# A change to a kernel

A Trainium2 kernel in raw Bass. Each change is traced through the code before it is run; then its result is given, and at the end why.

## The inputs

From the reference program:

~~~python
kernel_name = 'mk_xattn_ffn_d2_seqx_r8_fd53e4'
~~~

The reference program's inputs, by name, type and shape:

~~~text
x: float32 [4, 256, 256]
ctx_1024: float32 [4, 256, 128]
fside_BxSx2_0: float32 [4, 256, 2]
L0_xattn_in_proj_w: float32 [256, 128]
L0_xattn_conv_w: float32 [256, 1, 4]
L0_xattn_conv_b: float32 [256]
L0_xattn_x_proj_w: float32 [40, 256]
L0_xattn_dt_proj_w: float32 [256, 8]
L0_xattn_dt_proj_b: float32 [256]
L0_xattn_A_log: float32 [256, 16]
L0_xattn_D: float32 [256]
L0_ffn_w_gate: float32 [8, 256]
L0_ffn_w1: float32 [8, 704, 256]
L0_ffn_w2: float32 [8, 256, 704]
L0_ffn_w3: float32 [8, 704, 256]
L1_xattn_Wq: float32 [256, 256]
L1_xattn_Wkv: float32 [128, 512]
L1_xattn_Wout: float32 [256, 256]
L1_xattn_bout: float32 [256]
L1_ffn_ln_w: float32 [256]
L1_ffn_ln_b: float32 [256]
L1_ffn_W1: float32 [1024, 256]
L1_ffn_b1: float32 [1024]
L1_ffn_W2: float32 [256, 1024]
L1_ffn_b2: float32 [256]
~~~

## The kernel

This version passes the check below. Parts that the changes do not touch are left out, as marked.

~~~python
from contextlib import ExitStack
from functools import partial
import numpy as np
import concourse.bass as bass
from concourse import mybir
P = 128
B, L, H = 4, 256, 256
T = B * L
NT = T // P
CTX = 128
DI, NST, DTR, TAPS = 256, 16, 8, 4
ND = DI // P
PADL = L + TAPS - 1
E, I = 8, 704
IC = I // 2
KI = (I + P - 1) // P
SLOT_TILES = (2 * T + E * (P - 1)) // P
NHEAD, HD = 32, 8
HPU = 4
UNITS = B * NHEAD // HPU
HS = 32
F = 4 * H
# ... lines 23 to 29 stand in the diff
I32, U32 = mybir.dt.int32, mybir.dt.uint32
ALU = mybir.AluOpType
ACT = mybir.ActivationFunctionType
AX = mybir.AxisListType
LOG1P = ((1.0093576, 1.1060659), (-0.08225361, 3.257479), (-1.4247395, 2.7021122), (-2.3216915, 0.43240824))
LOG1P_SCALE = 0.0052326242
def _columns(*sizes):
    at, out = 0, {}
# ... lines 38 to 41 left out
MIX, MIX_N = _columns(("in_proj", DI), ("x_proj", ND * (96 + DTR)), ("conv_w", ND * TAPS),
                      ("conv_b", ND), ("dt_b", ND), ("skip", ND), ("a_log", ND * NST))
CON, CON_N = _columns(("ident", P), ("lut", LUTN), ("lut_key", LUTN), ("expert_order", NT * E),
# ... lines 45 to 47 left out
ROUTE, ROUTE_N = _columns(("w_gate", 2 * E), ("pos", NT * 8), ("wkv", 2 * H))
FILLED = 3
# ... lines 50 to 58 stand in the diff
    def peeled(r):
        for s, stage in stages:
            if 0 <= r - s < count:
                stage(r - s, (r - s) % turn)
    for r in range(first):
        peeled(r)
    if loops:
        with eng.Fori(0, loops) as v:
            for j in range(turn):
                for s, stage in stages:
                    stage(v * turn + (first + j - s), (first + j - s) % turn)
    for r in range(first + turn * loops, count + late):
        peeled(r)
def unrolled(count, stages):
    for r in range(count + max(late for late, _ in stages)):
        for late, stage in stages:
            if 0 <= r - late < count:
                stage(r - late)
def build(nc, x, ctx_t, mix, dt_proj, route, w13, w2, late, ffn_w1, ffn_w2, con, con16, bc_select, ident_b, out,
# ... lines 78 to 80 left out
    with ExitStack() as ctx:
        def sb(name, shape, dt=F32):
# ... lines 83 to 85 left out
        ps = ctx.enter_context(nc.psum_tensor("ps", [P, 8, 512], F32))
        xa = sb("resid", [P, NT, H])
        zrow = sb("zeros", [P, H])
        xn = sb("normed", [P, NT, H])
        ctxt = sb("ctx_t", [P, T])
        mixp = sb("mix_params", [P, MIX_N])
        dtp = sb("dt_proj", [P, DI])
        routep = sb("route_params", [P, ROUTE_N])
        cons = sb("constants", [P, CON_N])
        cons16 = sb("constants16", [P, 3 * P], F16)
        identb = sb("ident_b", [P, P], BF16)
        w1q = sb("w1_quant_t", [P, 2, F], BF16)
        w2q = sb("w2_quant_t", [P, F // P, H], BF16)
        stats = sb("stats", [P, NT, 6])
        mv = sb("mean_var", [P, NT, 2])
        sd = sb("deviation", [P, NT])
        rs = sb("inv_deviation", [P, NT])
        gate_w = sb("gate_weights", [P, 2, NT])
        slots_i = sb("slots", [P, 2, NT], I32)
        tile_expert = sb("tile_expert", [P, SLOT_TILES + 1], I32)
        ang = sb("angles", [P, 2 * NT * 8])
        ang2 = sb("angles_reduced", [P, 2 * NT * 8])
        sin8 = sb("signed_sin", [P, NT * 8])
        rope_s = sb("rope_scratch", [P, H])
        W13E = 2 * 2 * I
        W2E = KI * H
        weights = sb("weights", [P, E * (W13E + W2E)])
        work = sb("work", [P, 8000])
        w13s = weights[:, 0:E * W13E].rearrange("p (e m k n) -> p e m k n", e=E, m=2, k=2)
        w13h = weights[:, 0:E * W13E].bitcast(F16).rearrange("p (e m k n two) -> p e m k n two", e=E, m=2, k=2, two=2)
        chunks = weights[:, 0:E * W13E].rearrange("p (i n) -> p i n", n=SPLIT)
        chunks_h = weights[:, 0:E * W13E].bitcast(F16).rearrange("p (i n two) -> p i n two", n=SPLIT, two=2)
        NSPLIT = E * W13E // SPLIT
        w2s = weights[:, E * W13E:].rearrange("p (e j n) -> p e j n", e=E, j=KI)
        class Carve:
            def __init__(self, base, at=0):
                self.base, self.at = base, at
            def __call__(self, n, dt=F32):
                words = n if dt in (F32, I32, U32) else (n + 1) // 2
                got = self.base[:, self.at:self.at + words]
                self.at += words
                assert self.at <= self.base.shape[1], (self.at, self.base.shape)
                return got if dt == F32 else got.bitcast(dt)
        def col(table, tensor, name, a=0, b=None):
            lo, hi = table[name]
            return tensor[:, lo + a:(hi if b is None else lo + b)]
        ident = col(CON, cons, "ident")
        ident16, before16, ones16 = (cons16[:, i * P:(i + 1) * P] for i in range(3))
        EARLY = 5
# ... lines 135 to 141 left out
        state = [c(T) for _ in range(4)]
        mixed_y = [c(T) for _ in range(ND)]
        acoef = c(ND * NST)
        c = Carve(work)
        crow = [c(T) for _ in range(2)]
        dtl = c(T)
        c2 = Carve(weights, EARLY * W13E + 16 * P)
        c2.at = EARLY * W13E + 16 * P + T // 2 + 3 * ND * T
# ... lines 150 to 153 left out
        sp_squares += [sp_abs, Carve(work, 4 * T)(ND * T).rearrange("p (d t) -> p d t", d=ND)]
        c3b = Carve(work, 3 * T)
# ... lines 156 to 163 stand in the diff
        zero_pad, proj_mm, proj_copied, conv_done, u_done = map(
            sem, ("zero_pad", "proj_mm", "proj_copied", "conv_done", "u_done"))
        xproj_mm, bc_top, dtl_copied, dt_mm, sp_parts, bc_split, dt_ready, a_ready = map(
            sem, ("xproj_mm", "bc_top", "dtl_copied", "dt_mm", "sp_parts", "bc_split", "dt_ready", "a_ready"))
        b_mm, c_mm, c_copied, decay_done, drive_done, scan_done, prod_done, y_mm = map(
            sem, ("b_mm", "c_mm", "c_copied", "decay_done", "drive_done", "scan_done", "prod_done", "y_mm"))
        gate_done, gated, yt_mm, mixed = map(sem, ("gate_done", "gated", "yt_mm", "mixed"))
        xnt_mm, xnt_copied, logit_mm, picked, rank_mm, slots_ready, scattered = map(
            sem, ("xnt_mm", "xnt_copied", "logit_mm", "picked", "rank_mm", "slots_ready", "scattered"))
        wt_mm, wt_copied, wquant = map(sem, ("wt_mm", "wt_copied", "wquant"))
        row_in = [sem(f"row_in{i}") for i in range(2)]
        row_out = [sem(f"row_out{i}") for i in range(2)]
        row_mm, rowt_copied, up_mm, silu_done, h_done, ht_mm, ht_copied, down_mm, down_copied = map(
# ... lines 177 to 180 left out
        stack_zero, v_copied, roped, cast_hi, stacked, q_mm, rope_tab, sin_done = map(
            sem, ("stack_zero", "v_copied", "roped", "cast_hi", "stacked", "q_mm", "rope_tab", "sin_done"))
        k_mm, v_mm, k_saved, v_saved, k_roped, rope_step, sin_signed, stack_ones = map(
            sem, ("k_mm", "v_mm", "k_saved", "v_saved", "k_roped", "rope_step", "sin_signed", "stack_ones"))
        q_raw, pq_step, stacked_late, vst_zero = map(sem, ("q_raw", "pq_step", "stacked_late", "vst_zero"))
        y_saved = sem("y_saved")
# ... lines 187 to 201 left out
        rt_lut = c(NT * LUTN)
        mask16 = c(NT * E, F16)
        small = [c(NT) for _ in range(6)]
        cum = c(4 * E)
# ... lines 206 to 234 stand in the diff
        late_end = c.at
        qst = c(UNITS * 2 * P, F16).rearrange("p (u t r) -> p u t r", u=UNITS, t=2)
        kst = c(UNITS * 2 * P, F16).rearrange("p (u t r) -> p u t r", u=UNITS, t=2)
        vst = c(UNITS * 2 * P).rearrange("p (u t r) -> p u t r", u=UNITS, t=2)
# ... lines 239 to 266 left out
        gqt = [c(F, BF16).rearrange("p (k t) -> p k t", k=F // P) for _ in range(2)]
# ... lines 268 to 280 stand in the diff
            return st.rearrange("p (b g) t (j r) -> p b g t j r", b=B, r=HS)[:, t // 2, :, t % 2]
        @block.sync
        def _(sp):
            sp.dma_start(ctxt[:], ctx_t).then_inc(in_mix, 16)
            sp.dma_start(mixp[:], mix).then_inc(in_mix, 16)
            sp.dma_start(dtp[96:96 + DTR, :], dt_proj).then_inc(in_mix, 16)
# ... lines 287 to 292 left out
            if upto >= 2:
                def load_w13(e, loaded=in_w13):
                    sp.dma_start(w13s[:, e].rearrange("p m k n -> p (m k n)"), w13[e]).then_inc(loaded, 16)
                def load_w2(e):
                    sp.dma_start(w2s[:, e].rearrange("p j n -> p (j n)"), w2[e]).then_inc(in_w2, 16)
                for e in range(EARLY):
                    load_w13(e)
                sp.wait_ge(zero_pad, 3)
# ... lines 301 to 324 stand in the diff
            if upto < 4:
                sp.wait_ge([None, mixed, combined, attn_done][upto], [None, B, NT, NT][upto])
                sp.dma_start(out.rearrange("(t p) h -> p t h", p=P), xa[:]).then_inc(out_done, 16)
                sp.wait_ge(out_done, 16)
            else:
# ... lines 330 to 333 left out
                sp.wait_ge(out_done, 16 * NT)
        @block.gpsimd
        def _(pool):
            nc.gpsimd.memset(xpad[:, :, :, 0:TAPS - 1], 0.0).then_inc(zero_pad, 1)
# ... lines 338 to 361 stand in the diff
                ins.then_inc(rope_step, 1)
                pool.wait_ge(rope_step, steps[0])
            pool.wait_ge(k_saved, NT // 2)
            pool.wait_ge(sin_signed, 1)
# ... lines 366 to 459 left out
        def _(pe):
# ... lines 461 to 484 left out
            def spread(k):
# ... lines 486 to 495 left out
                last.then_inc(c_mm, 1)
            def add_y(k):
# ... lines 498 to 516 stand in the diff
                for half in halves:
                    pe.wait_ge(ln_out, seen - (NT // 2 if half == 0 else 0))
                    for k in range(2):
                        for t in range(4):
# ... lines 521 to 527 stand in the diff
                for k in range(2):
# ... lines 529 to 534 left out
            for t in range(NT - 1):
                after = NT - 1 - t
                mm(ps[:, 1, (t + 1) * E:NT * E], ones16,
                   mask16[:, t * E:(t + 1) * E].unsqueeze(1).broadcast_to([P, after, E]),
                   start=False, stop=(t == NT - 2), skip_group_check=True)
# ... lines 540 to 571 stand in the diff
            def turn_rows(i, b):
                pe.wait_ge(row_in[b], (i // 2) * 16 + 16 if isinstance(i, int) else (i - b) * 8 + 16)
                need(pe, row_low, i)
                for k in range(2):
                    last = nc.tensor.transpose(ps[:, 6, k * P:(k + 1) * P], xg[b][:, k * P:(k + 1) * P], ident)
# ... lines 577 to 582 stand in the diff
                for m in range(2):
# ... lines 584 to 609 left out
                last.then_inc(down_mm, 1)
# ... lines 611 to 619 stand in the diff
                        last = mm(ps[:, 4 + g, (t % 2) * H:(t % 2 + 1) * H], xnt3[:, k, t * P:(t + 1) * P],
# ... lines 621 to 765 left out
        def _(act):
            A = nc.scalar.activation
            ln_tiles = [0]
            def deviation(first=0, last=NT):
                ln_tiles[0] += last - first
                act.wait_ge(ln_mv, ln_tiles[0])
                A(sd[:, first:last], mv[:, first:last, 1], ACT.Sqrt, bias=eps_t).then_inc(ln_sd, 1)
            eps_t = EPS
            deviation()
            for d in range(ND):
                act.wait_ge(proj_mm, d + 1)
                for h in range(2):
                    A(xpad[:, d, 2 * h:2 * h + 2, TAPS - 1:], ps[:, 2 * d + h, :].rearrange("p (b l) -> p b l", b=2),
                      ACT.Copy).then_inc(proj_copied, 1)
# ... lines 780 to 785 stand in the diff
            A(bcst[0:96, :], ps[0:96, 4:6, :], ACT.Copy).then_inc(bc_top, 1)
            A(acoef, col(MIX, mixp, "a_log"), ACT.Exp).then_inc(act_step, 1)
            act.wait_ge(act_step, 1)
            A(acoef, acoef, ACT.Copy, scale=-1.0).then_inc(a_ready, 1)
            for d in range(ND):
                act.wait_ge(dt_mm, d + 1)
                v = ps[:, 2 * d:2 * d + 2, :]
                bias = col(MIX, mixp, "dt_b", d, d + 1)
# ... lines 794 to 801 left out
            def decays(k):
                d, n = k // NST, k % NST
                if k == 0:
                    act.wait_ge(dt_ready, ND)
                need(act, scan_done, k - 3)
# ... lines 807 to 889 stand in the diff
                A(silu_h[b].rearrange("p (h n) -> p h n", h=2), ps[:, 0:2, 0:IC], ACT.Silu,
                  scale=1.0 / WSCALE).then_inc(silu_done, 1)
            def copy_ht(i, b):
                act.wait_ge(ht_mm, 2 * i + 1)
                need(act, down_mm, i - 1)
                A(ht[b][:, 0:3, :], ps[:, 4, 0:3 * P], ACT.Copy).then_inc(ht_copied, 1)
# ... lines 896 to 901 left out
            def cast_tile(st, src, second, t):
                dst = of_units(st, t)
                src = src.rearrange("p (g j r) -> p g j r", g=8, r=HD)
                A(dst[:, :, :, 0:8], src, ACT.Copy).then_inc(cast_hi, 1)
                A(dst[:, :, :, second:second + 8], src, ACT.Copy).then_inc(cast_hi, 1)
            act.wait_ge(down_mm, SLOT_TILES)
            A(vst.rearrange("p u t r -> p (u t) r"), ident.unsqueeze(1).broadcast_to([P, 2 * UNITS, P]), ACT.Copy,
              scale=0.0).then_inc(vst_zero, 1)
            act.wait_ge(stack_ones, 1)
# ... lines 911 to 928 stand in the diff
                act.wait_ge(roped, t + 1)
# ... lines 930 to 939 left out
            def exps(n, b, heads):
                need(act, pv_mm, n - 1)
                for j in heads:
                    act.wait_ge(s_mm, HPU * n + (j + 1))
                    A(pexp[b % 2][:, 2 * j * L:2 * (j + 1) * L], ps[:, 4 + j % 2, :], ACT.Exp,
                      scale=float(1.0 / np.sqrt(HD))).then_inc(exp_done, 1)
# ... lines 946 to 989 left out
        def _(dve):
            v = nc.vector
            chain = [0]
            def link(ins):
                chain[0] += 1
                ins.then_inc(ln_chain, 1)
                dve.wait_ge(ln_chain, chain[0])
            sums, rounds, outs = [0], [0], [0]
            def ln_sums(src, t):
                sums[0] += 1
                v.bn_stats(stats[:, t, :], src[:, t, :]).then_inc(ln_stats, 1)
            def ln_moments(tiles=range(NT)):
                rounds[0] += 1
# ... lines 1003 to 1014 stand in the diff
                                    ALU.mult).then_inc(ln_out, 1)
                if sums_too:
                    for i, t in enumerate(tiles):
                        dve.wait_ge(ln_out, outs[0] - len(tiles) + i + 1)
                        ln_sums(dst, t)
# ... lines 1020 to 1073 left out
            def save_y(d):
                dve.wait_ge(y_mm, (d + 1) * NST)
                v.scalar_tensor_tensor(out=mixed_y[d], in0=u[:, d, :], scalar=col(MIX, mixp, "skip", d, d + 1),
                                       in1=ps[:, 6:8, :].rearrange("p a n -> p (a n)"), op0=ALU.mult, op1=ALU.add) \
                    .then_inc(y_saved, 1)
            def first_y(k):
# ... lines 1080 to 1112 stand in the diff
                link(v.tensor_scalar(am, am, 2.0 ** -100, None, ALU.max))
                link(v.tensor_scalar(e2.bitcast(I32), am.bitcast(I32), 0x7F800000, None, ALU.bitwise_and))
                link(v.tensor_scalar(inv.bitcast(I32), e2.bitcast(I32), -1.0, float(0x7F000000 + (6 << 23)),
                                     ALU.mult, ALU.add))
                link(v.tensor_scalar(sc, e2, 1.0 / 64, None, ALU.mult))
            def mx_quant(dst, src, y, scr, nb):
                def blocks(a):
                    return a.rearrange("p (n k) -> p n k", k=BLK)
                mx_scales(scr, blocks(src))
                _, _, inv, sc = scr
                link(v.tensor_tensor(blocks(y), blocks(src), inv.unsqueeze(2).broadcast_to([P, nb, BLK]), ALU.mult))
                link(v.tensor_scalar(y, y, MAGIC, -MAGIC, ALU.add, ALU.add))
# ... lines 1125 to 1136 stand in the diff
                return a.rearrange("p (t e) -> p t e", t=NT)
            def over(a):
                return a.unsqueeze(2).broadcast_to([P, NT, E])
            m_, k2_, ev, den, rec_, _ = small
# ... lines 1141 to 1151 left out
            link(v.tensor_tensor(v3(oh2), v3(key2), over(m_), ALU.is_equal))
# ... lines 1153 to 1167 stand in the diff
            link(v.tensor_scalar(tiles, tiles, MAGIC, -MAGIC, ALU.add, ALU.add))
            link(v.tensor_tensor_scan(upto_, col(CON, cons, "ones"), tiles, 0.0, ALU.mult, ALU.add))
            link(v.tensor_tensor(before, upto_, tiles, ALU.subtract))
            link(v.scalar_tensor_tensor(out=v3(pe_), in0=before.unsqueeze(1).broadcast_to([P, NT, E]),
                                        scalar=float(P), in1=v3(ps[:, 1, 0:NT * E]), op0=ALU.mult, op1=ALU.add))
# ... lines 1173 to 1187 stand in the diff
            link(v.tensor_scalar(ang2[:], ang2[:], -MAGIC, None, ALU.add))
# ... lines 1189 to 1194 stand in the diff
                need(dve, ht_mm, 2 * i - 2)
# ... lines 1196 to 1198 left out
            def rest_of_rows(i, b):
# ... lines 1200 to 1214 stand in the diff
                v.memset(kst.rearrange("p u t (j r) -> p (u t j) r", r=HS)[:, :, 24:25], -1.0).then_inc(stack_ones, 1)
            def low_halves(st, src, t, seen, low):
                dst = of_units(st, t)
# ... lines 1218 to 1360 left out
    lut = np.floor(np.exp(key / 128.0) * 65536)
    freq = np.array([1.0, 1.0, 0.01, 0.01] * 2, np.float32)
    before = np.triu(np.ones((P, P)), 1)
# ... lines 1364 to 1399 left out
~~~

## The check

Each version is built for the chip and then run in the instruction-level simulator with its race detector on. The run must end, and the outputs must be finite and agree with the reference within bounds. A version can fail by a data race, a semaphore race, a deadlock, NaN or inf, wrong values, a read of memory that it has not written, or a refusal by the build. The simulator fills memory that was never written with NaN and refuses most reads of bytes that still belong to an earlier tile.

## Change 1, to the kernel above

~~~diff
--- before.py
+++ after.py
@@ -23,7 +23,8 @@
 BLK = 32
 LUTN = 129
 WSCALE = 256.0
-SPLIT = 1024
+SPLIT = 704
+SCANNED = 3
 EPS = 1e-5
 MAGIC = 12582912.0
 F32, BF16, F16 = mybir.dt.float32, mybir.dt.bfloat16, mybir.dt.float16
@@ -50,9 +51,9 @@
 def need(eng, sem, value):
     if not isinstance(value, int) or value > 0:
         eng.wait_ge(sem, value)
-def skewed(eng, count, stages, turn=2):
+def skewed(eng, count, stages, turn=2, peel=0):
     late = max(s for s, _ in stages)
-    first = late + late % 2 + turn
+    first = max(late + late % 2 + turn, peel)
     loops = (count - first) // turn
     if loops < 2:
         loops = 0
@@ -156,8 +157,10 @@
         rem = c3b(T)
         in_x, in_mix, in_misc, in_con, in_late, in_ffnw, out_done, zeroed = map(
             sem, ("in_x", "in_mix", "in_misc", "in_con", "in_late", "in_ffnw", "out_done", "zeroed"))
-        in_w13, in_w13_next, in_w2, w_scaled, w_hi, w_lo_dve, w_lo_pool, w_placed, row_low = map(
-            sem, ("in_w13", "in_w13_next", "in_w2", "w_scaled", "w_hi", "w_lo_dve", "w_lo_pool", "w_placed", "row_low"))
+        in_w13, in_w13_late, in_w2, w_scaled, w_hi, w_lo, w_placed, row_low = map(
+            sem, ("in_w13", "in_w13_late", "in_w2", "w_scaled", "w_hi", "w_lo", "w_placed", "row_low"))
+        last_prod, gated_first, gates_done, sqrt_ready, silu_ready = map(
+            sem, ("last_prod", "gated_first", "gates_done", "sqrt_ready", "silu_ready"))
         in_ffn2 = sem("in_ffn2")
         ln_stats, ln_mv, ln_sd, ln_out, ln_chain = map(sem, ("ln_stats", "ln_mv", "ln_sd", "ln_out", "ln_chain"))
         dve_step, act_step = sem("dve_step"), sem("act_step")
@@ -206,29 +209,30 @@
         texp = c((SLOT_TILES + 1) * E)
         xnt_at = c.at
         xnt = c(2 * T).rearrange("p (k t) -> p k t", k=2)
-        fwq = c(2 * T, BF16)
-        fw_scr = [c(64) for _ in range(4)]
         c = Carve(work, xnt_at)
         xg = [c(H) for _ in range(2)]
         xgt = [[c(2 * P, F16) for _ in range(2)] for _ in range(2)]
         silu_h = [c(I) for _ in range(2)]
         hbuf = [c(I) for _ in range(2)]
-        vraw = c(NT * H).rearrange("p (t h) -> p t h", t=NT)
+        fw_raw = c(2 * F)
+        c = Carve(dtp)
+        fw_scr = [c(64) for _ in range(4)]
         c = Carve(work)
         ht = [c(KI * P).rearrange("p (j s) -> p j s", j=KI) for _ in range(2)]
         yrow = [c(H) for _ in range(2)]
         assert c.at <= xnt_at
-        W2_LATE = 5
-        fw_raw = [weights[:, E * W13E + W2_LATE * W2E + m * 2048:E * W13E + W2_LATE * W2E + (m + 1) * 2048]
-                  for m in range(2)]
-        split_at = work.shape[1] - 5 * SPLIT // 2
-        c = Carve(work, split_at)
-        rounded = [c(SPLIT, F16) for _ in range(5)]
-        SPLIT_POOL = range(5, 16)
-        SPLIT_DVE = [i for i in range(NSPLIT) if i not in SPLIT_POOL]
-        PRE_FROM, PRE_EARLY, PRE_TO = SPLIT_POOL[0] * SPLIT, EARLY * W13E, (SPLIT_POOL[-1] + 1) * SPLIT
-        PRE = (PRE_EARLY - PRE_FROM) // NST
-        assert PRE * NST == PRE_EARLY - PRE_FROM and PRE_TO <= (EARLY + 1) * W13E
+        rounded = [Carve(work, 4 * T + 64 + b * SPLIT // 2)(SPLIT, F16) for b in range(5)]
+        rounded_late = Carve(mixp)(SPLIT, F16)
+        STEPS = ND * NST
+        PER = W13E // SPLIT
+        NSCAN = SCANNED * PER
+        assert PER * SPLIT == W13E
+        PIECES = [("scale", 0), ("round", 0)]
+        for i in range(1, NSCAN):
+            PIECES += [("scale", i), ("round", i), ("place", i - 1)]
+        PIECES.append(("place", NSCAN - 1))
+        PIECE_AT = [3 + p * 28 // len(PIECES) for p in range(len(PIECES))]
+        ROUND_AT = {i: PIECE_AT[p] for p, (what, i) in enumerate(PIECES) if what == "round"}
         c = Carve(weights)
         gat = [[c(H) for _ in range(2)] for _ in range(4)]
         late_s = c(LATE_N)
@@ -268,13 +272,13 @@
         fs = [[c(F // BLK) for _ in range(4)] for _ in range(2)]
         f2 = [c(H, BF16) for _ in range(2)]
         r4 = [c(H, BF16) for _ in range(2)]
-        STEPS = ND * NST
         def driven(k):
             return ps[:, 2 * (k % 2):2 * (k % 2) + 2, :]
         bank16 = [ps[:, b, :].bitcast(F16) for b in range(8)]
         bankb = [ps[:, b, :].bitcast(BF16) for b in range(8)]
         block = ctx.enter_context(nc.Block())
         QN = 2
+        QUANT_FROM = 9
         VB, KB = (6, 7, 0, 3), (1, 2, 4, 5)
         QD = 2
         def of_units(st, t):
@@ -301,24 +305,22 @@
                 sp.dma_start(routed.rearrange("(i p) h -> p i h", p=P),
                              zrow[:].unsqueeze(1).broadcast_to([P, SLOT_TILES, H])).then_inc(zeroed, 16)
                 sp.wait_ge(mixed, B)
-                sp.dma_start(fw_raw[0], ffn_w1).then_inc(in_ffnw, 16)
-                load_w13(EARLY, in_w13_next)
-                sp.dma_start(fw_raw[1], ffn_w2).then_inc(in_ffn2, 16)
-                for e in range(EARLY + 1, E):
-                    load_w13(e)
-                for e in range(W2_LATE):
+                for e in range(EARLY, E):
+                    load_w13(e, in_w13_late)
+                for e in range(E):
                     load_w2(e)
-                sp.wait_ge(wquant, QN)
-                for e in range(W2_LATE, E):
-                    load_w2(e)
+                sp.dma_start(fw_raw, ffn_w1).then_inc(in_ffnw, 16)
                 sp.wait_ge(scattered, 32 * NT)
                 def load_rows(i, b):
                     need(sp, row_mm, i - 1)
                     sp.dma_start(xg[b], routed[bass.ds(i * P, P), :]).then_inc(row_in[b], 16)
+                    if isinstance(i, int) and i == QUANT_FROM + 7:
+                        sp.wait_ge(wquant, 1)
+                        sp.dma_start(fw_raw, ffn_w2).then_inc(in_ffn2, 16)
                 def store_rows(i, b):
                     sp.wait_ge(down_copied, i + 1)
                     sp.dma_start(expert_out[bass.ds(i * P, P), :], yrow[b]).then_inc(row_out[b], 16)
-                skewed(sp, SLOT_TILES, [(0, load_rows), (3, store_rows)])
+                skewed(sp, SLOT_TILES, [(0, load_rows), (3, store_rows)], peel=QUANT_FROM + 8)
             if upto >= 3:
                 sp.wait_ge(down_mm, SLOT_TILES)
                 sp.dma_start(late_s, late).then_inc(in_late, 16)
@@ -338,24 +340,46 @@
             nc.gpsimd.memset(bcst, 0.0).then_inc(zero_pad, 1)
             nc.gpsimd.memset(zrow[:], 0.0).then_inc(zero_pad, 1)
             def times_c(k):
-                pool.wait_ge(c_copied, k + 1)
-                pool.wait_ge(scan_done, k + 1)
-                nc.gpsimd.tensor_tensor(state[k % 4], state[k % 4], crow[k % 2], ALU.mult).then_inc(prod_done, 1)
-            unrolled(STEPS, [(0, times_c)])
+                if k < STEPS - 1:
+                    pool.wait_ge(c_copied, k + 1)
+                    pool.wait_ge(scan_done, k + 1)
+                if k < STEPS - 1:
+                    nc.gpsimd.tensor_tensor(state[k % 4], state[k % 4], crow[k % 2], ALU.mult).then_inc(prod_done, 1)
+            def low_w(k):
+                for i in range(NSCAN):
+                    if ROUND_AT[i] == k:
+                        pool.wait_ge(w_hi, i + 1)
+                        nc.gpsimd.tensor_tensor(chunks_h[:, i, :, 1], chunks[:, i, :], rounded[i % 5], ALU.subtract) \
+                          .then_inc(w_lo, 1)
+            def gate_first(k):
+                if k == NST + 3:
+                    pool.wait_ge(y_saved, 1)
+                    pool.wait_ge(gate_done, 1)
+                    yb = mixed_y[0].rearrange("p (b l) -> p b l", b=B)
+                    nc.gpsimd.tensor_tensor(yb, yb, xn[:].rearrange("p (b e) l -> p b e l", e=ND)[:, :, 0, :],
+                                            ALU.mult).then_inc(gated_first, 1)
+            unrolled(STEPS, [(0, times_c), (0, low_w), (0, gate_first)])
             if upto < 2:
                 return
-            for i in SPLIT_POOL:
-                pool.wait_ge(w_hi, i + 1)
-                nc.gpsimd.tensor_tensor(chunks_h[:, i, :, 1], chunks[:, i, :], rounded[i % 5], ALU.subtract) \
-                  .then_inc(w_lo_pool, 1)
             pool.wait_ge(zeroed, 16)
-            pool.wait_ge(slots_ready, 1)
             pool.wait_ge(ln_out, 2 * NT)
-            for t in range(NT):
-                for s in range(2):
+            for s in range(2):
+                pool.wait_ge(slots_ready, s + 1)
+                for t in range(NT):
                     pool.indirect_dma_start(
                         routed, bass.IndirectOffsetOnAxis(ap=slots_i[:, s, t:t + 1].bitcast(U32), axis=0),
                         xn[:, t, :], None).then_inc(scattered, 16)
+            pool.wait_ge(gates_done, 1)
+            pool.wait_ge(y_saved, ND)
+            for i in range(NSCAN, NSPLIT):
+                pool.wait_ge(w_scaled, NSCAN + i // PER - SCANNED + 1)
+                nc.gpsimd.tensor_copy(rounded_late, chunks[:, i, :]).then_inc(w_hi, 1)
+                pool.wait_ge(w_hi, i + 1)
+                nc.gpsimd.tensor_tensor(chunks_h[:, i, :, 1], chunks[:, i, :], rounded_late, ALU.subtract) \
+                  .then_inc(w_lo, 1)
+                pool.wait_ge(w_lo, i + 1)
+                nc.gpsimd.tensor_copy(chunks_h[:, i, :, 0], rounded_late).then_inc(w_placed, 1)
+                pool.wait_ge(w_placed, i + 1)
             steps = [0]
             def rope_link(ins):
                 steps[0] += 1
@@ -498,19 +522,31 @@
                 n = k % NST
                 if k == NST:
                     pe.wait_ge(y_saved, 1)
-                pe.wait_ge(prod_done, k + 1)
+                if k < STEPS - 1:
+                    pe.wait_ge(prod_done, k + 1)
                 for h in range(2):
+                    if k == STEPS - 1:
+                        pe.wait_ge(last_prod, h + 1)
                     last = mm(ps[:, 6 + h, :], ident, state[k % 4][:, h * 512:(h + 1) * 512],
                               start=(n == 0), stop=(n == NST - 1))
                 last.then_inc(y_mm, 1)
             unrolled(STEPS, [(0, spread), (2, add_y)])
-            pe.wait_ge(gated, ND)
+            def turn_y(b, d):
+                for h in range(2):
+                    last = nc.tensor.transpose(ps[:, b, h * H + d * P:h * H + (d + 1) * P],
+                                               mixed_y[d][:, b * L + h * P:b * L + (h + 1) * P], ident)
+                return last
+            def hold_array(count):
+                for _ in range(count):
+                    mm(ps[:, 7, :], ident16, ident16.unsqueeze(1).broadcast_to([P, 4, P]), start=True, stop=True,
+                       skip_group_check=True)
+            pe.wait_ge(scan_done, STEPS)
+            pe.wait_ge(gated_first, 1)
             for b in range(B):
-                for h in range(2):
-                    for d in range(ND):
-                        last = nc.tensor.transpose(ps[:, b, h * H + d * P:h * H + (d + 1) * P],
-                                                   mixed_y[d][:, b * L + h * P:b * L + (h + 1) * P], ident)
-                last.then_inc(yt_mm, 1)
+                turn_y(b, 0)
+            pe.wait_ge(gated, 1)
+            for b in range(B):
+                turn_y(b, 1).then_inc(yt_mm, 1)
             if upto < 2:
                 return
             def transpose_normed(dst_banks, seen, halves=(0, 1)):
@@ -521,7 +557,9 @@
                             last = nc.tensor.transpose(ps[:, dst_banks + 2 * k + half, t * P:(t + 1) * P],
                                                        xn[:, half * 4 + t, k * P:(k + 1) * P], ident)
                         last.then_inc(xnt_mm, 1)
+            hold_array(8)
             pe.wait_ge(mixed, B)
+            hold_array(8)
             transpose_normed(4, 2 * NT)
             for t in range(NT):
                 pe.wait_ge(xnt_copied, 2 + t // 4 * 2)
@@ -540,32 +578,25 @@
             for t in range(NT):
                 last = mm(ps[:, 2, 0:E], ones16, mask16[:, t * E:(t + 1) * E], start=(t == 0), stop=(t == NT - 1))
             last.then_inc(rank_mm, 1)
-            def turn_weights(m):
-                pe.wait_ge(wquant, m + 1)
-                need(pe, wt_copied, 2 * m)
+            def turn_weights(m, bank):
                 for q in range(2):
                     for t in range(8):
-                        src = fwq[:, t * H + q * P:t * H + (q + 1) * P] if m == 0 else \
-                            fwq[:, q * F + t * P:q * F + (t + 1) * P]
-                        last = nc.tensor.transpose(bankb[4 + q][:, t * P:(t + 1) * P], src, identb[:])
+                        src = w1q[:, t // 4, (t % 4) * H + q * P:(t % 4) * H + (q + 1) * P] if m == 0 else \
+                            w2q[:, q * 4 + t // 2, (t % 2) * P:(t % 2 + 1) * P]
+                        last = nc.tensor.transpose(bankb[bank + q][:, t * P:(t + 1) * P], src, identb[:])
                     last.then_inc(wt_mm, 1)
             def project_ctx(g, bank, first, done):
                 for t in range(2 * g, 2 * g + 2):
                     last = mm(ps[:, bank, (t % 2) * H:(t % 2 + 1) * H], ctxt[:, t * P:(t + 1) * P],
                               col(ROUTE, routep, "wkv", first, first + H), start=True, stop=True)
                 last.then_inc(done, 1)
-            turn_weights(0)
+            pe.wait_ge(slots_ready, 1)
             for g in range(NT // 2):
-                project_ctx(g, VB[g], H, v_mm)
-            pe.wait_ge(slots_ready, 1)
-            project_ctx(0, KB[0], 0, k_mm)
-            project_ctx(1, KB[1], 0, k_mm)
-            turn_weights(1)
-            pe.wait_ge(wt_copied, 2 * QN)
-            project_ctx(2, KB[2], 0, k_mm)
-            project_ctx(3, KB[3], 0, k_mm)
+                project_ctx(g, KB[g], 0, k_mm)
+            pe.wait_ge(scattered, 32 * NT)
+            hold_array(12)
+            pe.wait_ge(slots_ready, 3)
             pe.wait_ge(k_saved, NT // 2)
-            pe.wait_ge(w_placed, NSPLIT)
             pe.wait_ge(in_w2, 16 * E)
             def expert_of(i):
                 return pe.value_load(tile_expert[0:1, bass.ds(i, 1)], min_val=0, max_val=E - 1)
@@ -577,6 +608,7 @@
                 last.then_inc(row_mm, 1)
             def up(i, b):
                 e = expert_of(i)
+                pe.wait_ge(w_placed, e * PER + PER)
                 pe.wait_ge(row_low, i + 1)
                 need(pe, h_done, i)
                 parts = ((0, 0), (0, 1), (1, 0))
@@ -611,9 +643,17 @@
             skewed(pe, SLOT_TILES, [(2, turn_h), (0, turn_rows), (1, up), (2, down)])
             if upto < 3:
                 return
+            for g in range(NT // 2):
+                project_ctx(g, g, H, v_mm)
+            pe.wait_ge(wquant, QN)
+            pe.wait_ge(down_copied, SLOT_TILES)
+            for m in range(QN):
+                turn_weights(m, 4 + 2 * m)
             pe.wait_ge(in_late, 16)
-            pe.wait_ge(down_copied, SLOT_TILES)
+            pe.wait_ge(v_copied, NT)
             def project_q(g):
+                if g == 0:
+                    pe.wait_ge(wt_copied, 2 * QN)
                 pe.wait_ge(xnt_copied, 6 + g // 2 * 2)
                 for t in range(2 * g, 2 * g + 2):
                     for k in range(2):
@@ -780,6 +820,8 @@
             for d in range(ND):
                 act.wait_ge(conv_done, d + 1)
                 A(u[:, d, :], conv[:, d, :], ACT.Silu, bias=col(MIX, mixp, "conv_b", d, d + 1)).then_inc(u_done, 1)
+            act.wait_ge(ln_out, NT)
+            A(xn[:], xn[:], ACT.Silu).then_inc(gate_done, 1)
             act.wait_ge(xproj_mm, 1)
             A(dtl[96:96 + DTR, :], ps[96:96 + DTR, 4:6, :], ACT.Copy).then_inc(dtl_copied, 1)
             act.wait_ge(zero_pad, 2)
@@ -807,83 +849,60 @@
                 A(decay[k % 4], dts[:, d, :], ACT.Exp, scale=acoef[:, n + d * NST:n + d * NST + 1]) \
                     .then_inc(decay_done, 1)
             def copy_c(k):
+                if k == STEPS - 1:
+                    return
                 act.wait_ge(c_mm, k + 1)
                 need(act, prod_done, k - 1)
                 A(crow[k % 2], ps[:, 4:6, :], ACT.Copy).then_inc(c_copied, 1)
-            def prescale(k):
-                if k == 0:
-                    act.wait_ge(in_w13, 16 * EARLY)
-                if k % ND == 0:
-                    words = weights[:, k // ND * PRE + PRE_FROM:(k // ND + 1) * PRE + PRE_FROM]
-                    A(words, words, ACT.Copy, scale=WSCALE).then_inc(w_scaled, 1)
-            unrolled(STEPS, [(0, decays), (0, copy_c), (0, prescale)] if upto >= 2 else [(0, decays), (0, copy_c)])
-            act.wait_ge(ln_out, NT)
-            A(xn[:], xn[:], ACT.Silu).then_inc(gate_done, 1)
+            def split_w(k):
+                for (what, i), at in zip(PIECES, PIECE_AT):
+                    if at != k:
+                        continue
+                    if what == "scale":
+                        if i == 0:
+                            act.wait_ge(in_w13, 16 * EARLY)
+                        A(chunks[:, i, :], chunks[:, i, :], ACT.Copy, scale=WSCALE).then_inc(w_scaled, 1)
+                    elif what == "round":
+                        act.wait_ge(w_scaled, i + 1)
+                        need(act, w_placed, i - 4)
+                        A(rounded[i % 5], chunks[:, i, :], ACT.Copy).then_inc(w_hi, 1)
+                    else:
+                        act.wait_ge(w_lo, i + 1)
+                        A(chunks_h[:, i, :, 0], rounded[i % 5], ACT.Copy).then_inc(w_placed, 1)
+            unrolled(STEPS, [(0, decays), (0, copy_c), (0, split_w)] if upto >= 2 else [(0, decays), (0, copy_c)])
             if upto < 2:
                 return
-            def round_w(i):
-                if (i + 1) * SPLIT <= (EARLY + 1) * W13E:
-                    act.wait_ge(in_w13, 16 * EARLY)
-                else:
-                    act.wait_ge(in_w13, 16 * (E - 1))
-                need(act, w_placed, i - 4)
-                if i in SPLIT_POOL:
-                    act.wait_ge(w_scaled, NST + int((i + 1) * SPLIT > PRE_EARLY))
-                A(rounded[i % 5], chunks[:, i, :], ACT.Copy, scale=1.0 if i in SPLIT_POOL else WSCALE) \
-                    .then_inc(w_hi, 1)
-            def place_w(first, last):
-                for i in range(first, last):
-                    if i in SPLIT_DVE:
-                        act.wait_ge(w_lo_dve, SPLIT_DVE.index(i) + 1)
-                    else:
-                        act.wait_ge(w_lo_pool, SPLIT_POOL.index(i) + 1)
-                    A(chunks_h[:, i, :, 0], rounded[i % 5], ACT.Copy).then_inc(w_placed, 1)
-                    if i + 5 < NSPLIT:
-                        round_w(i + 5)
-            for i in range(5):
-                round_w(i)
-            place_w(0, 7)
+            A(sd[:, 0:1], ident[:, 0:1], ACT.Sqrt, bias=eps_t).then_inc(sqrt_ready, 1)
             def copy_normed(dst, bank, seen, steps=range(4)):
                 for i in steps:
                     half, k = i // 2, i % 2
                     act.wait_ge(xnt_mm, seen + i + 1)
                     A(dst[:, k, half * 512:(half + 1) * 512], ps[:, bank + 2 * k + half, :], ACT.Copy) \
                         .then_inc(xnt_copied, 1)
-            deviation()
+            act.wait_ge(sqrt_ready, 1)
+            for half in range(2):
+                deviation(half * NT // 2, (half + 1) * NT // 2)
             copy_normed(xnt, 4, 0)
-            place_w(7, 8)
-            act.wait_ge(in_w13_next, 16)
-            A(weights[:, PRE_EARLY:PRE_TO], weights[:, PRE_EARLY:PRE_TO], ACT.Copy, scale=WSCALE) \
-                .then_inc(w_scaled, 1)
-            place_w(8, 12)
-            for m, dst in enumerate((w1q, w2q)):
-                for q in range(2):
-                    act.wait_ge(wt_mm, 2 * m + q + 1)
-                    if m == 0:
-                        A(w1q[:, q, :], bankb[4 + q], ACT.Copy).then_inc(wt_copied, 1)
-                    else:
-                        A(w2q[:, :, q * P:(q + 1) * P], bankb[4 + q].rearrange("p (t r) -> p t r", r=P),
-                          ACT.Copy).then_inc(wt_copied, 1)
-                if m == 0:
-                    place_w(12, SPLIT_POOL[-1] + 1)
-            place_w(SPLIT_POOL[-1] + 1, NSPLIT)
-            act.wait_ge(w_placed, NSPLIT)
-            for g in range(NT // 2):
-                act.wait_ge(v_mm, g + 1)
-                A(vraw[:, 2 * g:2 * g + 2, :], ps[:, VB[g], :], ACT.Copy).then_inc(v_saved, 1)
+            for e in range(SCANNED, E):
+                if e == EARLY:
+                    act.wait_ge(in_w13_late, 16 * (E - EARLY))
+                words = weights[:, e * W13E:(e + 1) * W13E]
+                A(words, words, ACT.Copy, scale=WSCALE).then_inc(w_scaled, 1)
+            act.wait_ge(rope_tab, 1)
+            A(ang[:], ang2[:], ACT.Sin).then_inc(sin_done, 1)
+            act.wait_ge(sqrt_ready, 1)
+            A(sd[:, 0:1], ident[:, 0:1], ACT.Silu).then_inc(silu_ready, 1)
             act.wait_ge(scattered, 32 * NT)
             for g in range(NT // 2):
                 act.wait_ge(k_mm, g + 1)
                 A(xn[:, 2 * g:2 * g + 2, :], ps[:, KB[g], :], ACT.Copy).then_inc(k_saved, 1)
-            act.wait_ge(slots_ready, 1)
+            act.wait_ge(gates_done, 1)
+            act.wait_ge(slots_ready, 3)
             act.wait_ge(logit_mm, 1)
             def copy_rows(i, b):
                 act.wait_ge(row_mm, i + 1)
                 need(act, up_mm, 2 * i - 2)
                 A(xgt[b][0], ps[:, 6, 0:2 * P], ACT.Copy).then_inc(rowt_copied, 1)
-                if isinstance(i, int) and i == 0:
-                    act.wait_ge(rope_tab, 1)
-                    A(ang[:], ang2[:], ACT.Sin).then_inc(sin_done, 1)
             def silus(i, b):
                 act.wait_ge(up_mm, 2 * i + 1)
                 need(act, h_done, i - 1)
@@ -911,18 +930,31 @@
             act.wait_ge(k_roped, NT)
             for t in range(NT):
                 cast_tile(kst, xn[:, t, :], 8, t)
-            def stack_v(first, last):
-                for t in range(first, last):
-                    A(of_units(vst, t)[:, :, :, 0:HD], vraw[:, t, :].rearrange("p (g j r) -> p g j r", g=8, r=HD),
+            def stack_v(g):
+                act.wait_ge(v_mm, g + 1)
+                for t in range(2):
+                    A(of_units(vst, 2 * g + t)[:, :, :, 0:HD],
+                      ps[:, g, t * H:(t + 1) * H].rearrange("p (g j r) -> p g j r", g=8, r=HD),
                       ACT.Copy).then_inc(v_copied, 1)
+            def copy_weights():
+                for m, dst in enumerate((w1q, w2q)):
+                    act.wait_ge(wt_mm, 2 * m + 2)
+                    for q in range(2):
+                        if m == 0:
+                            A(w1q[:, q, :], bankb[4 + q], ACT.Copy).then_inc(wt_copied, 1)
+                        else:
+                            A(w2q[:, :, q * P:(q + 1) * P], bankb[6 + q].rearrange("p (t r) -> p t r", r=P),
+                              ACT.Copy).then_inc(wt_copied, 1)
             def save_q(g):
                 act.wait_ge(q_mm, g + 1)
                 A(rope_a[:, 2 * g * H:2 * (g + 1) * H], ps[:, 4 + g, :], ACT.Copy).then_inc(q_raw, 1)
             act.wait_ge(vst_zero, 1)
-            act.wait_ge(v_saved, NT // 2)
-            stack_v(0, NT)
+            for g in range(NT // 2):
+                stack_v(g)
             for half in range(2):
                 deviation(half * NT // 2, (half + 1) * NT // 2)
+                if half == 0:
+                    copy_weights()
                 copy_normed(xnt3, 0, 4, (2 * half, 2 * half + 1))
             act.wait_ge(stack_zero, 1)
             for t in range(QD):
@@ -1003,12 +1035,12 @@
                 dve.wait_ge(ln_stats, sums[0])
                 for t in tiles:
                     v.bn_aggr(mv[:, t, :], stats[:, t, :]).then_inc(ln_mv, 1)
-            def ln_scale(tiles):
-                dve.wait_ge(ln_sd, rounds[0])
+            def ln_scale(tiles, back=0):
+                dve.wait_ge(ln_sd, rounds[0] - back)
                 at = slice(tiles[0], tiles[-1] + 1)
                 link(v.reciprocal(rs[:, at], sd[:, at]))
-            def ln_apply(src, dst, tiles=range(NT), sums_too=False):
-                ln_scale(tiles)
+            def ln_apply(src, dst, tiles=range(NT), sums_too=False, back=0):
+                ln_scale(tiles, back)
                 for t in tiles:
                     outs[0] += 1
                     v.tensor_scalar(dst[:, t, :], src[:, t, :], mv[:, t, 0:1], rs[:, t:t + 1], ALU.subtract,
@@ -1080,33 +1112,34 @@
                 if k == NST + 1:
                     save_y(0)
             unrolled(STEPS, [(0, drives), (0, scans), (0, first_y)])
-            def rests(chunk_numbers):
-                for i in chunk_numbers:
-                    dve.wait_ge(w_hi, i + 1)
-                    v.scalar_tensor_tensor(out=chunks_h[:, i, :, 1], in0=chunks[:, i, :], scalar=WSCALE,
-                                           in1=rounded[i % 5], op0=ALU.mult, op1=ALU.subtract).then_inc(w_lo_dve, 1)
-            if upto >= 2:
-                rests(SPLIT_DVE[:2])
+            dve.wait_ge(c_mm, STEPS)
+            dve.wait_ge(scan_done, STEPS)
+            for h in range(2):
+                st = state[(STEPS - 1) % 4][:, h * 512:(h + 1) * 512]
+                v.tensor_tensor(st, st, ps[:, 4 + h, :], ALU.mult).then_inc(last_prod, 1)
             save_y(ND - 1)
             dve.wait_ge(gate_done, 1)
             dve.wait_ge(y_saved, ND)
-            for d in range(ND):
-                yb = mixed_y[d].rearrange("p (b l) -> p b l", b=B)
-                v.tensor_tensor(yb, yb, xn[:].rearrange("p (b e) l -> p b e l", e=ND)[:, :, d, :], ALU.mult) \
-                    .then_inc(gated, 1)
-            for b in range(B):
+            yb = mixed_y[1].rearrange("p (b l) -> p b l", b=B)
+            v.tensor_tensor(yb, yb, xn[:].rearrange("p (b e) l -> p b e l", e=ND)[:, :, 1, :], ALU.mult) \
+                .then_inc(gated, 1)
+            def add_mixed(b):
                 dve.wait_ge(yt_mm, b + 1)
                 v.tensor_tensor(xa[:, 2 * b:2 * b + 2, :].rearrange("p a h -> p (a h)"),
                                 xa[:, 2 * b:2 * b + 2, :].rearrange("p a h -> p (a h)"), ps[:, b, :], ALU.add) \
                     .then_inc(mixed, 1)
+            for half in range(2):
+                for b in range(2 * half, 2 * half + 2):
+                    add_mixed(b)
+                for b in range(2 * half, 2 * half + 2):
+                    dve.wait_ge(mixed, b + 1)
+                    for t in range(2 * b, 2 * b + 2):
+                        ln_sums(xa, t)
+                ln_moments(range(half * NT // 2, (half + 1) * NT // 2))
             if upto < 2:
                 return
-            rests(SPLIT_DVE[2:SPLIT_POOL[0]])
-            dve.wait_ge(mixed, B)
-            for t in range(NT):
-                ln_sums(xa, t)
-            ln_moments()
-            ln_apply(xa, xn)
+            for half in range(2):
+                ln_apply(xa, xn, range(half * NT // 2, (half + 1) * NT // 2), back=1 - half)
             def mx_scales(scr, amax_in):
                 am, e2, inv, sc = scr
                 link(v.tensor_reduce(am, amax_in, AX.X, ALU.max, apply_absolute_value=True))
@@ -1125,12 +1158,21 @@
                 return v.scalar_tensor_tensor(out=blocks(dst), in0=blocks(y), scalar=127.0,
                                               in1=sc.unsqueeze(2).broadcast_to([P, nb, BLK]), op0=ALU.min,
                                               op1=ALU.mult)
-            def quant_weights(m):
-                dve.wait_ge((in_ffnw, in_ffn2)[m], 16)
-                if m:
-                    dve.wait_ge(wt_mm, 2 * m)
-                mx_quant(fwq, fw_raw[m], fw_raw[m], fw_scr, 64).then_inc(wquant, 1)
-            quant_weights(0)
+            def quant_weights(m, step):
+                dst = (w1q, w2q)[m].rearrange("p a b -> p (a b)").rearrange("p (n k) -> p n k", k=BLK)
+                raw = fw_raw.rearrange("p (n k) -> p n k", k=BLK)
+                _, _, inv, sc = fw_scr
+                if step == 0:
+                    dve.wait_ge((in_ffnw, in_ffn2)[m], 16)
+                    mx_scales(fw_scr, raw)
+                elif step == 1:
+                    link(v.tensor_tensor(raw, raw, inv.unsqueeze(2).broadcast_to([P, 64, BLK]), ALU.mult))
+                elif step == 2:
+                    link(v.tensor_scalar(fw_raw, fw_raw, MAGIC, -MAGIC, ALU.add, ALU.add))
+                else:
+                    v.scalar_tensor_tensor(out=dst, in0=raw, scalar=127.0,
+                                           in1=sc.unsqueeze(2).broadcast_to([P, 64, BLK]), op0=ALU.min,
+                                           op1=ALU.mult).then_inc(wquant, 1)
             dve.wait_ge(logit_mm, 1)
             li, sh, key, key2, oh1, oh2, pe_, tmp = rt[:8]
             def v3(a):
@@ -1153,15 +1195,6 @@
             v.tensor_tensor(mask16, oh1, oh2, ALU.add).then_inc(picked, 1)
             link(v.tensor_tensor(tmp, oh2, sh, ALU.mult))
             link(v.tensor_reduce(k2_, v3(tmp), AX.X, ALU.add))
-            lt = rt_lut.rearrange("p (t n) -> p t n", t=NT)
-            link(v.tensor_tensor(lt, col(CON, cons, "lut_key").unsqueeze(1).broadcast_to([P, NT, LUTN]),
-                                 k2_.unsqueeze(2).broadcast_to([P, NT, LUTN]), ALU.is_equal))
-            link(v.tensor_tensor(lt, lt, col(CON, cons, "lut").unsqueeze(1).broadcast_to([P, NT, LUTN]), ALU.mult))
-            link(v.tensor_reduce(ev, lt, AX.X, ALU.add))
-            link(v.tensor_scalar(den, ev, 65536.0, None, ALU.add))
-            link(v.reciprocal(rec_, den))
-            link(v.tensor_scalar(gate_w[:, 0, :], rec_, 65536.0, None, ALU.mult))
-            link(v.tensor_tensor(gate_w[:, 1, :], rec_, ev, ALU.mult))
             dve.wait_ge(rank_mm, 1)
             tiles, upto_, before = cum[:, 0:E], cum[:, E:2 * E], cum[:, 2 * E:3 * E]
             link(v.tensor_scalar(tiles, ps[:, 2, 0:E], 1.0 / P, (P - 1.0) / P - 0.5 + 0.5 / P, ALU.mult, ALU.add))
@@ -1173,15 +1206,17 @@
             for s, oh in enumerate((oh1, oh2)):
                 link(v.tensor_tensor(tmp, oh, pe_, ALU.mult))
                 link(v.tensor_reduce(m_, v3(tmp), AX.X, ALU.add))
-                link(v.tensor_copy(slots_i[:, s, :], m_))
+                v.tensor_copy(slots_i[:, s, :], m_).then_inc(slots_ready, 1)
+                if s == 0:
+                    dve.wait_ge(slots_ready, 1)
             tx = texp.rearrange("p (i e) -> p i e", e=E)
             link(v.tensor_tensor(tx, col(CON, cons, "tile_index").unsqueeze(2).broadcast_to([P, SLOT_TILES + 1, E]),
                                  upto_.unsqueeze(1).broadcast_to([P, SLOT_TILES + 1, E]), ALU.is_ge))
             te = rt_lut[:, 0:SLOT_TILES + 1]
             link(v.tensor_reduce(te, tx, AX.X, ALU.add))
-            v.tensor_scalar(tile_expert[:], te, float(E - 1), None, ALU.min).then_inc(slots_ready, 1)
-            quant_weights(1)
-            rests(SPLIT_DVE[SPLIT_POOL[0]:])
+            link(v.tensor_scalar(tile_expert[:], te, float(E - 1), None, ALU.min))
+            dve.wait_ge(slots_ready, 2)
+            v.memset(m_, 0.0).then_inc(slots_ready, 1)
             link(v.tensor_tensor(ang[:, 0:64], col(ROUTE, routep, "pos"), col(CON, cons, "freq"), ALU.mult))
             link(v.tensor_scalar(ang[:, 64:128], ang[:, 0:64], float(np.pi / 2), None, ALU.add))
             link(v.tensor_scalar(ang2[:], ang[:], float(1 / (2 * np.pi)), MAGIC, ALU.mult, ALU.add))
@@ -1189,6 +1224,20 @@
             link(v.scalar_tensor_tensor(out=ang2[:], in0=ang2[:], scalar=float(-2 * np.pi), in1=ang[:], op0=ALU.mult,
                                         op1=ALU.add))
             v.tensor_scalar(ang2[:], ang2[:], 3.1415925, -3.1415925, ALU.min, ALU.max).then_inc(rope_tab, 1)
+            dve.wait_ge(scattered, 16 * (2 * NT - 2))
+            lt = rt_lut.rearrange("p (t n) -> p t n", t=NT)
+            link(v.tensor_tensor(lt, col(CON, cons, "lut_key").unsqueeze(1).broadcast_to([P, NT, LUTN]),
+                                 k2_.unsqueeze(2).broadcast_to([P, NT, LUTN]), ALU.is_equal))
+            link(v.tensor_tensor(lt, lt, col(CON, cons, "lut").unsqueeze(1).broadcast_to([P, NT, LUTN]), ALU.mult))
+            link(v.tensor_reduce(ev, lt, AX.X, ALU.add))
+            link(v.tensor_scalar(den, ev, 65536.0, None, ALU.add))
+            link(v.reciprocal(rec_, den))
+            link(v.tensor_scalar(gate_w[:, 0, :], rec_, 65536.0, None, ALU.mult))
+            link(v.tensor_tensor(gate_w[:, 1, :], rec_, ev, ALU.mult))
+            dve.wait_ge(sin_done, 1)
+            v.tensor_tensor(sin8[:], ang[:, 0:64], col(CON, cons, "rope_sign"), ALU.mult).then_inc(sin_signed, 1)
+            dve.wait_ge(sin_signed, 1)
+            v.memset(ev, 0.0).then_inc(gates_done, 1)
             def gate_h(i, b):
                 dve.wait_ge(up_mm, 2 * i + 2)
                 dve.wait_ge(silu_done, i + 1)
@@ -1200,15 +1249,15 @@
                 dve.wait_ge(rowt_copied, i + 1)
                 need(dve, up_mm, 2 * i - 2)
                 v.tensor_tensor(xgt[b][1], ps[:, 6, 0:2 * P], xgt[b][0], ALU.subtract).then_inc(row_low, 1)
-                if isinstance(i, int) and i == 0:
-                    dve.wait_ge(sin_done, 1)
-                    v.tensor_tensor(sin8[:], ang[:, 0:64], col(CON, cons, "rope_sign"), ALU.mult) \
-                        .then_inc(sin_signed, 1)
             def copy_down(i, b):
                 dve.wait_ge(down_mm, i + 1)
                 need(dve, row_out[b], (i // 2) * 16 if isinstance(i, int) else (i - b) * 8)
                 v.tensor_scalar(yrow[b], ps[:, 7, 0:H], 1.0 / WSCALE, None, ALU.mult).then_inc(down_copied, 1)
-            skewed(dve, SLOT_TILES, [(0, rest_of_rows), (1, gate_h), (2, copy_down)])
+            def quants(i, b):
+                for m in range(QN):
+                    if 0 <= i - QUANT_FROM - 9 * m < 4:
+                        quant_weights(m, i - QUANT_FROM - 9 * m)
+            skewed(dve, SLOT_TILES, [(0, rest_of_rows), (1, gate_h), (1, quants), (2, copy_down)], peel=SLOT_TILES)
             if upto >= 3:
                 dve.wait_ge(down_mm, SLOT_TILES)
                 link(v.memset(kst.rearrange("p u t r -> p (u t r)").bitcast(U32), 0))
~~~

### Trace

1. Hunks in order.
 - Constants: SPLIT 704, SCANNED 3. `skewed` gains `peel`.
 - Semaphores: in_w13_late, one w_lo, last_prod, gated_first, gates_done.
 - Buffers: fw_raw in `work`, fw_scr in `dtp`, `rounded` at work 4T+64, rounded_late in `mixp`; the PIECES schedule.
 - SP: late loads, with ffn_w2 fetched inside the row loop.
 - Pool: last product dropped, low_w, gate_first, scatter by s, late expert split.
 - PE: last_prod, turn_y, hold_array on bank 7, context projections moved, waits by expert.
 - ACT: early Silu of xn, split_w, dummy Sqrt and Silu on sd, weight copies after the loop.
 - DVE: last product, halved LN, gate arithmetic after `dve.wait_ge(scattered, 16 * (2 * NT - 2))`, quants in the loop.

2. Does the piece schedule close? W13E = 2816, so PER = 4 and NSCAN = 12. PIECES has 36 entries, and PIECE_AT runs from 3 to 30. Round i is p=3i and place i is p=3i+4, except place 11 at p=35. Round 0 is at step 3, round 11 at step 28, place 11 at step 30. Pool subtracts in the round's step, and its `times_c(k)` needs only ACT and DVE work of step k. ACT waits for w_lo at least two steps later. Reusing rounded[i%5] needs w_placed i-4, and i-1 pieces are placed by then. No cycle.

3. Are w_hi, w_lo and w_placed mixed by two engines? ACT gives w_hi and w_placed 1..12, Pool gives 13..32. Pool begins after gates_done, which DVE raises after sin_done. ACT issues the Sin after place 11, and the Trainium skill calls ScalarE's queue strict FIFO. For i=12 Pool waits w_scaled 12+3-3+1 = 13, which is the first whole-expert scale. Experts 5 to 7 wait for all 48 of in_w13_late. PE waits 4e+4. The counts agree.

4. Is rounded_late room and free? It takes 352 words; MIX_N is 256+208+8+2+2+2+32 = 510. The last printed reader of mixp is save_y(1), and Pool waits y_saved 2. `dtp` has 256 columns and fw_scr needs 256. rounded ends at 4160+1760 = 5920, while SP fills fw_raw only after mixed = 4. Place 11 precedes decays(31) on ACT, and mixed depends on that decay. Closed.

5. Last product: copy_c skips k=31, so c_copied ends at 31 and prod_done at 31. DVE waits c_mm 32 and scan_done 32, multiplies state[3] by banks 4 and 5, and raises last_prod to 1 and 2. PE waits h+1 for each half. ACT's read for k=30 must precede c_mm 32 if the unprinted body of `spread` waits for it; those lines are left out. save_y(1) then waits y_mm 32.

6. Gate: the Silu of xn now follows both conv_done waits, so both projections have run, and it waits ln_out 8. Pool gates half 0 at k=19 after y_saved 1, which DVE gives at k=17. PE needs gated_first before turn_y(b,0) and gated before turn_y(b,1). Banks 0 to 3 are free after scan_done 32. hold_array writes bank 7 after gated, so after save_y(1) has read it. The 12-fold one follows the routing copies of banks 4 to 7.

7. LN counts: ln_mv 8, 12, 16; ln_sd 1, 2, 3. Half 0 waits 3-1 = 2, half 1 waits 3. PE's first half waits ln_out 12, the second 16. The dummy Sqrt is waited for; the dummy Silu comes after rope_tab, so DVE's reciprocals have read sd. The late deviation depends, through DVE, on far later ACT work.

8. Routing: slots_ready goes 1, 2, 3, all from DVE. Banks 1 and 2 are read before the first slot copy, so `project_ctx(g, KB[g], ...)` after slots_ready 1 is safe. te shares rt_lut, but tile_expert is linked before lt is written. ht overwrites that region only after ACT has waited gates_done.

9. Row loop, SP: peel = 17, so first = 17, loops = (23-17)//2 = 3, and rows 17 to 22 take b=(17+j-s)%2, the right parity. At i=16 SP waits wquant 1, from DVE's quants(12) at round 13. There copy_down(11) needs 80 on row_out[1], met by stores 1, 3, 5, 7, 9. DVE peels all 23; m=1 runs at i=18..21. No deadlock.

10. After the loop: v goes to banks 0 to 3, whose readers closed before the last down. Weight transposes use banks 4 to 7 after down_copied 23. ACT waits wt_mm 2 and 4 before overwriting w1q and w2q. project_q(0) waits wt_copied 4. v_copied reaches 8 before the normed transposes. Whether anything unprinted reuses ctxt is not shown.

11. The new scatter wait. Pool issues 16 indirect DMAs, each `.then_inc(scattered, 16)`, without a wait on `scattered` between them; slots_ready gates only the start of each group of eight. The total is 256. DVE waits for 16*(16-2) = 224. Which increments meet 224? The second group's eight DMAs are all issued after slots_ready 2 with nothing waiting for completion. Any fourteen completions, or sixteen partial ones, give 224. The Trainium skill says that on SWDGE each of 16 engines posts its own +1, and that two DMAs through one engine or queue are not ordered in completion.

12. Does some other line order them? The other printed waits on `scattered` (SP, PE, ACT) ask for 32*NT = 256, the full count. Elsewhere the kernel separates such streams: in_w13 against in_w13_late, in_ffnw against in_ffn2, row_in per buffer. The 224 wait protects no data: lt, k2_ and gate_w are not touched by the scatter. So values stay right, yet the wait itself can be met by different increments, which is the check's definition of a semaphore race.

13. Weighing: the data paths and counts close, and no deadlock or bank conflict was found. The one open place is the partial wait at 224 over sixteen unordered DMAs. It is present on every schedule unless the detector treats the one Pool queue as completing in order, which the Trainium skill denies. Forecast: a semaphore race on `scattered`.

Verdict before the run: it fails with a semaphore race (chance of passing: 42 in 100).

### Result

The version failed with a semaphore race.

~~~text
SemaphoreRace: DVE (I-5565) waits for semaphore $160 scattered >= 224, which can be met by Pool (I-357) (incremented it to 16), Pool (I-360) (incremented it to 32), Pool (I-363) (incremented it to 48), Pool (I-366) (incremented it to 64), Pool (I-369) (incremented it to 80), Pool (I-372) (incremented it to 96), Pool (I-375) (incremented it to 112), Pool (I-378) (incremented it to 128), Pool (I-382) (incremented it to 144), Pool (I-385) (incremented it to 160), Pool (I-388) (incremented it to 176), Pool (I-391) (incremented it to 192), Pool (I-394) (incremented it to 208), Pool (I-397) (incremented it to 224) and also by Pool (I-363) (incremented it to 48), Pool (I-366) (incremented it to 64), Pool (I-369) (incremented it to 80), Pool (I-372) (incremented it to 96), Pool (I-375) (incremented it to 112), Pool (I-378) (incremented it to 128), Pool (I-382) (incremented it to 144), Pool (I-38
~~~

## Trying a fix

Steps 11 and 12 found this fault: DVE (I-5565) waits for `scattered >= 224`, while Pool's sixteen scatters reach 256. The message, cut at its end, lists two alternative sets. The repair must count every scatter; the other printed waits on `scattered` already ask for `32 * NT`.

~~~diff
--- before.py
+++ after.py
@@ -1225,5 +1225,5 @@
                                         op1=ALU.add))
             v.tensor_scalar(ang2[:], ang2[:], 3.1415925, -3.1415925, ALU.min, ALU.max).then_inc(rope_tab, 1)
-            dve.wait_ge(scattered, 16 * (2 * NT - 2))
+            dve.wait_ge(scattered, 32 * NT)
             lt = rt_lut.rearrange("p (t n) -> p t n", t=NT)
             link(v.tensor_tensor(lt, col(CON, cons, "lut_key").unsqueeze(1).broadcast_to([P, NT, LUTN]),
~~~

At 256 all sixteen increments are needed, so no subset can meet the wait. It adds no cycle: the scatters need `slots_ready` 1 and 2, `zeroed` and `ln_out` 16, all raised without the gate arithmetic, and Pool waits for `gates_done` only after issuing them. The remaining risk is a second fault that this message hid, in the reused buffers or in lines left out; the printed counts give no sign of one. Chance of passing: 77 in 100.

The patched version passed the check.

The run confirms that a wait for all 256 closes the race and deadlocks nothing in the simulator; the patched version was not run on a chip. The patch adds more order than needed: the gate arithmetic reads nothing that the scatters write, yet it now waits until all sixteen have landed. The try's sentence that the repair must count every scatter is too strong: without a wait on `scattered` at this place, as before the change, this race could not arise either. The patch satisfies the check; no data fault that it would mend is visible in the printed code. No other printed wait on `scattered` needs mending.

## Why change 1 failed

The deciding rule concerns a wait for at least a count. An increment that it did not count is safe when ordered after the wait, or after the increments that it counted. Here two scatters' increments are ordered after neither. The Trainium skill's page "DMA: Bandwidth & Descriptors" says why: each SDMA engine posts its own +1, and nothing orders DMAs across the engines.

Before the change the gate arithmetic had no wait on `scattered`, and every printed wait on it asked for the full count.

In the printed code the wait guards no data. The following lines use `rt_lut`, `k2_`, `ev` and `gate_w`, while the scatters read `xn` and `slots_i`. On a chip an early 224 would only start this arithmetic sooner, so the fault is likely checker only (not run).

The trace in hindsight. The forecast was right. Step 11 decided it, and its counts 256 and 224 hold. Step 12 rightly found that the wait protects no data. Its phrase "the check's definition of a semaphore race" goes too far: the check names the fault without defining it.

One slip, in step 2: "Round i is p=3i". Round 0 is at p=1, since `PIECES` starts with scale 0 and round 0. Its step is 3 + 28 // 36 = 3 either way, so nothing follows from it.

Step 5 rested on left-out lines of `spread`, and step 10 left reuse of `ctxt` open. The result settles step 13's doubt whether the detector treats the Pool queue as completing in order: it does not. The patched version keeps the lines of steps 5 and 10, and it passed in the simulator.

To carry over. When a change adds a wait on a semaphore that several in-flight DMAs raise, compare the threshold with the total that may be raised before the wait is met. A lower threshold is safe when the increments it leaves out are ordered after the wait or after the ones it counts. Issue from one queue does not give that order, and the check reports the race even when no data depends on the wait.
